# A change to a kernel

A Trainium2 kernel in Tile. Each change is traced through the code before it is run; then its result is given, and at the end why.

## The inputs

From the reference program:

~~~python
kernel_name = 'mk_gnn_preln_d2_gnn_r16_5e939a'
~~~

The reference program's inputs, by name, type and shape:

~~~text
x: float32 [6250, 256]
src: int32 [106250]
dst: int32 [106250]
edge_type_8: int32 [106250]
L0_gnn_W_rel: float32 [3, 8, 256, 256]
L0_gnn_W_root: float32 [3, 256, 256]
L0_gnn_bias: float32 [3, 256]
L1_gnn_Wv: float32 [256, 256]
L1_gnn_bv: float32 [256]
L1_gnn_wq: float32 [256]
L1_gnn_bq: float32 []
L1_gnn_wk: float32 [256]
L1_gnn_bk: float32 []
~~~

## The kernel

This version passes the check below. Parts that the changes do not touch are left out, as marked.

~~~python
import math
from contextlib import ExitStack
import concourse.bass as bass
import concourse.tile as tile
from concourse import mybir
from concourse.bass import ds
from concourse.masks import make_identity
from concourse._compat import with_exitstack
F32 = mybir.dt.float32
BF16 = mybir.dt.bfloat16
I32 = mybir.dt.int32
AF = mybir.ActivationFunctionType
ALU = mybir.AluOpType
AX = mybir.AxisListType
PSUM = bass.MemoryType.PSUM
DRAM = bass.MemoryType.DRAM
P = 128
KS = 19
NO_NODE = 1 << 20
MASKED = -1.0e30
FLOOR = -1.0e29
# ... lines 22 to 28 stand in the diff
GE = 4336
GK = 32
GP = 4
BUDGET = 8.5
STEP = 135
LEAD = 4
WIDE = 191
BITS = 6
OWN = 1024
MOVES = ((1 << BITS) - 1) * 8
def rows_bcast(src: bass.AP, n: int) -> bass.AP:
    return bass.AP(tensor=src.tensor, offset=src.offset, ap=[[0, P], [1, n]])
def nodes_before(e: int, mean: float) -> tuple[int, int]:
    wander = SPREAD * math.sqrt(mean - 1.0) / mean**1.5 * math.sqrt(e)
    return (max(math.floor(e / mean - wander - 1.5), 0) if e else 0,
            math.ceil(e / mean + wander + 1.5) if e else 0)
def general_path(
# ... lines 46 to 61 left out
    spare: bass.AP,
    spare_rows: bass.AP,
):
    nc = tc.nc
    N, D = x.shape
    E = src.shape[0]
    L, R = w_rel.shape[0], w_rel.shape[1]
    KH = D // P
    NT = -(-N // P)
    BP = -(-E // (P * KS))
    EP = BP * KS
    NB = P * BP
    HX = D + 1
    groups = [list(range(g, min(g + 4, NT))) for g in range(0, NT, 4)]
    def rows(t: int) -> int:
        return min(P, N - t * P)
    consts = ctx.enter_context(tc.tile_pool(name="consts", bufs=1))
    dram = ctx.enter_context(tc.tile_pool(name="dram", bufs=1, space=DRAM))
    accp = ctx.enter_context(tc.tile_pool(name="accp", bufs=1))
# ... lines 81 to 87 left out
    etab = dram.tile([NB + P, 3 * KS], I32)
    xr = dram.tile([N, R * D], F32)
    hx = dram.tile([N, HX], F32)
    xr_rows = xr.rearrange("n (r e) -> (n r) e", e=D)
    first0 = consts.tile([1, NT], I32)
    first = consts.tile([1, NT], I32)
    span_i = consts.tile([1, 1], I32)
    with tc.tile_pool(name="prep", bufs=1) as prep, \
            tc.tile_pool(name="prep_ps", bufs=1, space=PSUM) as prep_ps:
        def load_edges(name: str, a: bass.AP, fill: int):
            s = prep.tile([P, EP], I32, name=name)
            nc.vector.memset(s, fill)
            full, rest = divmod(E, EP)
# ... lines 101 to 112 left out
        et = prep.tile([P, BP, 3, KS], I32)
        nc.vector.scalar_tensor_tensor(et[:, :, 0, :], src_s, float(R), typ_s,
                                       op0=ALU.mult, op1=ALU.add)
# ... lines 116 to 119 left out
        pad = prep.tile([P, 3 * KS], I32)
# ... lines 121 to 129 left out
        up = prep.tile([P, BP], F32)
        down = prep.tile([P, BP], F32)
        for t_, base, step, n, mult in ((begins, 0, P, NT, 0), (ends, P, P, NT, 0),
                                        (up, 1, 1, BP, BP), (down, NB, -1, BP, -BP)):
# ... lines 134 to 136 left out
        over_t = lambda a: a.unsqueeze(1).to_broadcast(shape)
        over_b = lambda a: a.unsqueeze(2).to_broadcast(shape)
# ... lines 139 to 144 left out
        nc.vector.tensor_tensor(key, has, over_t(up), ALU.mult)
# ... lines 146 to 154 left out
        nc.tensor.transpose(r_ps, k_max.to_broadcast([P, P]), ident)
        lo_r = prep.tile([1, NT], F32)
        nc.vector.tensor_scalar(lo_r, r_ps[0:1, NT:2 * NT], -1.0, float(NB),
                                op0=ALU.mult, op1=ALU.add)
# ... lines 159 to 162 left out
    span = nc.values_load(span_i, min_val=0, max_val=NB)
    acc = accp.tile([P, NT, D], F32)
    def windows(body):
        nc.vector.tensor_copy(first, first0)
        with tc.For_i(0, span, P):
            with tc.tile_pool(name="ewp", bufs=4) as ewp:
                for t in range(NT):
                    at = nc.sync.value_load(first[0:1, t:t + 1], min_val=0, max_val=NB)
                    ew = ewp.tile([P, 3 * KS], I32, name="ew")
                    nc.sync.dma_start(ew, etab[ds(at, P), :])
# ... lines 173 to 177 left out
    def gather(to: bass.AP, table: bass.AP, index: bass.AP):
        nc.gpsimd.indirect_dma_start(
            out=to, out_offset=None, in_=table,
            in_offset=bass.IndirectOffsetOnAxis(ap=index, axis=0))
    by_edge = [P, KS, P]
    nodes_b = iota_n.unsqueeze(1).to_broadcast(by_edge)
    def load_x(pool, ts: list[int]):
        xt = pool.tile([P, 4, D], F32, name="xt")
# ... lines 186 to 208 left out
    def relu_t(pool, ps_pool, a: bass.AP):
        pt = ps_pool.tile([P, KH, P], F32, name="pt", bufs=2)
# ... lines 211 to 215 left out
    with tc.tile_pool(name="weights", bufs=2) as wp:
        def load_weights(l: int):
            wr = wp.tile([P, KH, R, D], F32, name="wr")
            for k in range(KH):
                nc.sync.dma_start(
                    wr[:, k], w_rel[l, :, k * P:(k + 1) * P, :].rearrange("r p e -> p r e"))
            wo = wp.tile([P, KH, D], F32, name="wo")
            nc.sync.dma_start(wo, w_root[l].rearrange("(k p) e -> p k e", p=P))
            bb = wp.tile([P, D], F32, name="bb")
            nc.sync.dma_start(bb, rows_bcast(bias[l], D))
            return wr, wo, bb
        def transform(pool, ps_pool, t: int, ht: bass.AP, weights):
            wr, wo, bb = weights
            xs = pool.tile([P, R * D], F32, name="xs", bufs=1)
            for g in range(R // 2):
# ... lines 231 to 234 left out
                to = xs[:, 2 * g * D:(2 * g + 2) * D]
# ... lines 236 to 244 left out
        weights = load_weights(0)
        with tc.tile_pool(name="tw", bufs=2) as tw, \
                tc.tile_pool(name="tps", bufs=2, space=PSUM) as tps:
            for ts in groups:
                xt = load_x(tw, ts)
# ... lines 250 to 252 left out
        for l in range(L):
            if l + 1 < L:
                weights = load_weights(l + 1)
            with tc.tile_pool(name="sw", bufs=2) as sw, \
                    tc.tile_pool(name="sps", bufs=2, space=PSUM) as sps:
                def add_messages(t: int, ew, local):
                    msg = spare_rows[:, :KS, :]
                    for j in range(KS):
                        gather(msg[:, j, :], xr_rows, ew[:, j:j + 1])
                    hot = sw.tile(by_edge, F32, name="hot")
# ... lines 263 to 270 left out
            if l + 1 < L:
                with tc.tile_pool(name="tw", bufs=2) as tw, \
                        tc.tile_pool(name="tps", bufs=2, space=PSUM) as tps:
# ... lines 274 to 281 left out
    for to, of in ((bv_s, bv), (wq_s, wq), (wk_s, wk)):
# ... lines 283 to 285 left out
    for to, of in ((bq_s, bq), (bk_s, bk)):
# ... lines 287 to 294 left out
    with tc.tile_pool(name="hw", bufs=3) as hw, \
            tc.tile_pool(name="hps", bufs=2, space=PSUM) as hps:
        for ts in groups:
            xt = load_x(hw, ts)
# ... lines 299 to 318 left out
    with tc.tile_pool(name="aw", bufs=2) as aw, \
            tc.tile_pool(name="aps", bufs=2, space=PSUM) as aps:
# ... lines 321 to 399 left out
):
    nc = tc.nc
    N, D = x.shape
    E = src.shape[0]
    L, R = w_rel.shape[0], w_rel.shape[1]
    KH = D // P
    HX = D + 1
    NT = -(-N // P)
    NG = E // GE
    REST = E - NG * GE
    KR = -(-math.ceil(REST * (1 - N / E) + 4) // P) if REST else 0
    NC = NG * GK + KR
    PB = GP * GK
    NB = -(-NC // PB)
    NW = -(-(NC - LAST) // CW) + 1
# ... lines 415 to 417 left out
    sizes = [k for _, n, _, k in runs for _ in range(n)]
    first_c = [sum(sizes[:t]) for t in range(NW)]
    NA = -(-CW // PART)
    mean = NC * P / N
    near = [(nodes_before(P * k, mean)[0], nodes_before(P * k + P, mean)[1]) for k in range(PART)]
    far = [nodes_before(P * PART * a, mean) for a in range(NA)]
# ... lines 424 to 427 left out
    spans = {n: P if n > PART else P // 2 for n in ranges}
# ... lines 429 to 431 left out
    WMAX = R * max(b - a for a, b in near)
    WMAX_W = max(b - a for n in ranges for a, b in ranges_w[n])
# ... lines 434 to 436 left out
    keep = ctx.enter_context(tc.tile_pool(name="keep", bufs=1))
    dram = ctx.enter_context(tc.tile_pool(name="tables", bufs=1, space=DRAM))
# ... lines 439 to 445 left out
    tab = [dram.tile([N + P, 3 * D], BF16, name=f"tab{i}") for i in range(L)]
    hx = dram.tile([N + P, HX], F32, name="hx")
    xa = dram.tile([N + P, D], F32, name="xa")
    src_t = keep.tile([P, NC], I32)
    seg = keep.tile([P, NC], F32)
    seg_p = keep.tile([P, NW], F32)
# ... lines 452 to 456 left out
    base_i = keep.tile([1, NW], I32)
    part_i = keep.tile([1, NA, NW], I32)
# ... lines 459 to 469 left out
    raws = ctx.enter_context(tc.tile_pool(name="raws", bufs=1, side="right")).tile(
# ... lines 471 to 487 left out
    nw = first.enter_context(tc.tile_pool(name="nw", bufs=4))
    xts = []
    def load_x(eng):
        ts = groups[len(xts)]
        xt = nw.tile([P, 4, D], F32, name="xt", bufs=7)
# ... lines 493 to 502 left out
    def statistics(g: int):
        n = len(groups[g])
        xt = xts[g]
# ... lines 506 to 544 left out
    def high(g: int):
        n = len(groups[g])
        xt = xts[g]
# ... lines 548 to 553 left out
    def less(g: int, part: int):
        n = len(groups[g])
        xt, hml = xts[g][:, :n, :], ready[g]
# ... lines 557 to 594 left out
    with tc.tile_pool(name="prep", bufs=1) as prep, \
            tc.tile_pool(name="prep_ps", bufs=1, space=PSUM) as prep_ps, \
            tc.tile_pool(name="moves", bufs=1, space=PSUM) as mps:
        WL = WIDE + 2
        LB = NG // GP
        def load_edges(name: str, a: bass.AP, front: int, fill: int, eng):
# ... lines 601 to 603 left out
            def load(to: bass.AP, g: int, i: int, dims):
                at = a.offset + g * GE + i * STEP - LEAD
# ... lines 606 to 634 left out
        for _ in range(2):
# ... lines 636 to 638 left out
        for _ in range(5):
# ... lines 640 to 680 left out
        diag = prep.tile([PB, NB, PB], F32)
# ... lines 682 to 692 left out
        ahead = prep.tile([PB, NB, WIDE], I32)
        word = prep.tile([PB, NB, WIDE], I32)
        nxt = prep.tile([PB, NB, WIDE], I32, name="nxt")
        some = prep.tile([PB, NB, WIDE], I32, name="some")
# ... lines 697 to 703 left out
        def compact(bs: slice):
# ... lines 705 to 740 left out
            for k in range(BITS):
                m = mps.tile([PB, 4, WIDE], I32, name="m")
                s_, n1 = 1 << k, n - (1 << k)
# ... lines 744 to 758 left out
        def turned(name: str, only: int | None = None):
            for b in range(0, NB, 4) if only is None else [only]:
                pt = prep_ps.tile([P, 4 * PB], F32, name="turn", bufs=3)
# ... lines 762 to 767 left out
        def tables():
# ... lines 769 to 800 left out
            nc.vector.tensor_scalar_mul(seg_b, b_ps, float(R))
            yield 1.5
            over = prep.tile([PB, NB, P], F32, name="part", bufs=2).rearrange("p b c -> p (b c)")[:, :NC]
            for (at, l_v, n), (_, d_v, _), (_, sg_v, _), (_, st_v, _), (_, o_v, _) in zip(
                    by_window(loc), by_window(dst_t), by_window(seg), by_window(seg_t),
                    by_window(over)):
                shape = [P, at.stop - at.start, n]
                nc.vector.scalar_tensor_tensor(
                    l_v, d_v, 1.0 / R, base_b[:, at].unsqueeze(2).to_broadcast(shape),
                    op0=ALU.mult, op1=ALU.subtract)
                for k in range(0, n, PART):
                    z = min(k + PART, n)
                    nc.vector.tensor_tensor(
                        sg_v[:, :, k:z], st_v[:, :, k:z],
                        seg_b[:, k // PART, at].unsqueeze(2).to_broadcast(shape[:2] + [z - k]),
                        ALU.subtract)
                nc.vector.tensor_tensor(sg_v, sg_v, lows[n].unsqueeze(1).to_broadcast(shape),
                                        ALU.subtract)
                nc.vector.tensor_tensor(o_v, sg_v, wides[n].unsqueeze(1).to_broadcast(shape),
# ... lines 820 to 822 left out
            nc.vector.memset(seg_p[:, 0:1], -1.0)
            for at, view in in_front(dst_t):
                nc.vector.scalar_tensor_tensor(loc_p[:, at], view, 1.0 / R, base_b[:, at],
                                               op0=ALU.mult, op1=ALU.subtract)
            for at, view in in_front(seg_t):
                nc.vector.tensor_tensor(seg_p[:, at], view, seg_b[:, 0, at], ALU.subtract)
# ... lines 829 to 831 left out
            counts = viol[:PB, 20:23]
# ... lines 833 to 836 left out
            def at_most(a: bass.AP, most: float):
                v = next(vs)
# ... lines 839 to 841 left out
            def at_least(a: bass.AP, least: float):
                v = next(vs)
                v = viol[:a.shape[0], v:v + 1]
                nc.vector.tensor_reduce(v, a, AX.X if len(a.shape) == 2 else AX.XY, ALU.min)
                nc.vector.tensor_scalar(v, v, -1.0, least - 0.5, op0=ALU.mult, op1=ALU.add)
            def count_of():
                i = next(ns)
                return counts[:, i:i + 1]
            at_most(over, -1.0)
            scr = prep.tile([P, NC], F32, name="low_b")
            nc.vector.scalar_tensor_tensor(scr, seg, float(-4 * OWN), seg, op0=ALU.is_gt, op1=ALU.mult)
            at_least(scr, 0.0)
            yield 2.9
            least = prep.tile([PB, NB, WIDE + 1], F32, name="some")
# ... lines 856 to 859 left out
            nc.vector.tensor_scalar_add(counts, counts, -0.5)
            for rows_, bs in ((PB, slice(0, LB)), (NG % GP * GK + KR, slice(LB, LB + 1))):
                at_least(ahead[:rows_, bs, 0], float(OWN))
                at_most(ahead[:rows_, bs, WIDE - 1], float(OWN + (1 << BITS) - 1))
            end = GE - 1 - (GK - 1) * STEP + LEAD
            for rows_, bs in ((PB, slice(0, LB)), (NG % GP * GK, slice(LB, LB + 1))):
                if rows_:
                    t_ = prep.tile([PB, NB], F32, name="t_", bufs=2)
                    nc.vector.tensor_scalar(t_[:rows_, bs], ahead[:rows_, bs, end], -1.0,
                                            float(OWN + end - (P - 1)), op0=ALU.mult, op1=ALU.add)
# ... lines 870 to 872 left out
            if REST:
                at_most(first_d[:, LB:LB + 1], float(N - (REST - KR * P)))
            yield 1.5
            for a in range(1, NA):
                at_least(part_f[:, a, :NW - 1], float(far[a][0]))
                at_most(part_f[:, a, :NW - 1], float(far[a][1]))
            row = prep.tile([1, NW], F32)
            nc.vector.tensor_sub(row, front, base)
            at_most(row, -1.0)
            row = prep.tile([1, NW], F32)
            nc.vector.tensor_sub(row[:, :NW - 1], base[:, 1:], base[:, :NW - 1])
            at_most(row[:, :NW - 1], float(P))
            at_most(base[:, 0:1], 0.0)
            at_most(base[:, NW - 2:NW - 1], float(N - P))
            at_most(base[:, NW - 1:NW], float(N - 1))
            at_least(base[:, NW - 1:NW], float(N - spans[LAST]))
# ... lines 889 to 893 left out
            nc.tensor.transpose(bad_ps, bad.to_broadcast([P, P]), ident)
# ... lines 895 to 903 left out
            nc.vector.tensor_add(lane_w, lane, base_b[:, NW - 1:NW])
            nc.vector.tensor_copy(last_i, lane_w)
            nc.vector.tensor_scalar_min(lane_w, lane_w, float(N - 1))
            nc.vector.tensor_copy(last_c, lane_w)
            yield 0.4
        def index():
            for b in range(0, NB, 4):
# ... lines 911 to 914 left out
                for pt, cs in turned("src", b):
                    nc.vector.tensor_scalar_min(src_t[:, cs], pt, float(N - 1))
                for t in range(NW):
                    if cs.start <= first_c[t] + raw_k[t][0] < cs.stop:
                        gather_raw(raws[:, t, 0, :], t, 0)
                yield 0.4
            for name in ("at", "rel", "own"):
# ... lines 922 to 924 left out
        work = index()
        for g in range(by_act):
            pass_on(g, work, BUDGET)
        for _ in work:
            pass
    more = ctx.enter_context(tc.tile_pool(name="more", bufs=1, side="right")).tile(
        [P, MORE, 1, D], F32)
    for t in range(MORE):
        gather_raw(more[:, t, 0, :], t, 1)
    def raw_rows(t: int, j: int) -> bass.AP:
        return (more if j else raws)[:, t]
    for g in range(by_act, len(groups) + 3):
        pass_on(g, iter(()), 0.0)
    first.close()
    def ordered_path():
        cst = path.enter_context(tc.tile_pool(name="cst", bufs=1))
        cps = path.enter_context(tc.tile_pool(name="cps", bufs=1, space=PSUM))
        up = cps.tile([P, WMAX], F32)
        nc.vector.tensor_copy(up, up_s)
        k_n = cst.tile([P, NW], F32)
        loops = cst.tile([P, NW, P], BF16)
# ... lines 946 to 954 stand in the diff
            nc.vector.scalar_tensor_tensor(first, after[0:1, 0:1], 0.0, base[:, t:t + 1],
                                           op0=ALU.mult, op1=ALU.add)
            return nc.sync.value_load(first[0:1, 0:1], min_val=0,
                                      max_val=N - P if t < NW - 1 else N - 1)
# ... lines 959 to 965 stand in the diff
            one = s.enter_context(tc.tile_pool(name="ones", bufs=1))
            gps = s.enter_context(tc.tile_pool(name="gps", bufs=2, space=PSUM))
            ops = s.enter_context(tc.tile_pool(name="ops", bufs=1, space=PSUM))
            AHEAD = 5
            FROM, UPTO = 2, CW - 3
# ... lines 971 to 997 stand in the diff
                for (w, b, _, _), w_of, b_of in zip(heads, (wq, wk), (bq, bk)):
                    nc.sync.dma_start(w, rows_bcast(w_of, D))
                    nc.sync.dma_start(b, rows_bcast(b_of, 1))
            def turn_heads():
# ... lines 1002 to 1009 stand in the diff
                            accum_out=col[:, h:h + 1])
                        nc.vector.tensor_scalar(diag[:, h, :], ident, col[:, h:h + 1], None,
                                                op0=ALU.mult)
                        nc.tensor.matmul(pt[:, h, :], ones_p, diag[:, h, :], start=(h == 0),
                                         stop=(h == KH - 1), skip_group_check=True)
                    nc.scalar.copy(u, pt.rearrange("p h f -> p (h f)"))
                    nc.vector.scalar_tensor_tensor(scr, bv_s, 1.0, w, op0=ALU.mult, op1=ALU.mult,
                                                   accum_out=c)
                    nc.vector.tensor_add(c, c, b)
            def norm_split(msg: bass.AP, xr: bass.AP):
                mv, std = moments(rp, xr, 1)
                yield
                nc.vector.reciprocal(std[:, :1], std[:, :1])
                rstd = std
                v = xr[:, 0, :]
                nc.vector.tensor_scalar(v, v, mv[:, 0, 0:1], rstd[:, 0:1], op0=ALU.subtract,
                                        op1=ALU.mult)
                nc.scalar.activation(msg[:, 0, :], v, AF.Relu)
                yield
                nc.vector.scalar_tensor_tensor(v, v, 0.0, msg[:, 0, :], op0=ALU.max,
                                               op1=ALU.subtract)
                nc.scalar.copy(msg[:, 1, :], v)
                yield
                nc.vector.tensor_sub(msg[:, 2, :], v, msg[:, 1, :])
                yield
            def count_loops(t: int):
                n = sizes[t]
                c0 = first_c[t]
                width = max(hi - lo for lo, hi in ranges_w[n])
                rel = op.tile([P, CW], F32, name="rel")
                nc.vector.tensor_sub(rel[:, :n], loc[:, c0:c0 + n], lows_n[n])
                hot = op.tile([P, CW, WMAX_W], BF16, name="hot_n")
                nc.vector.tensor_tensor(
# ... lines 1043 to 1049 stand in the diff
                                     skip_group_check=True)
                    if k % 2:
                        yield
                nc.scalar.copy(loops[:, t, :spans[n]], pl[:, :spans[n]])
                yield
# ... lines 1055 to 1061 stand in the diff
                                         ident_b[:m, :m], start=(k == 0 and i == 0),
                                         stop=(k == KH - 1 and i == 2), skip_group_check=True)
                nc.scalar.copy(x_t[:, :, :m], pt[:, :, :m])
                if m == P:
                    nc.scalar.copy(ag[:, :, :, P:], zeros)
                yield x_t
                for r in range(R):
                    nc.vector.scalar_tensor_tensor(
                        ag[:, :, r, :m], loops[:, t, :m].unsqueeze(1).to_broadcast([P, KH, m]),
                        float(r + 1), x_t[:, :, :m], op0=ALU.is_equal, op1=ALU.mult)
                    if r % 3 == 2:
                        yield x_t
            def evacuate(bank, ag: bass.AP, at, m: int):
# ... lines 1075 to 1088 stand in the diff
                po = ops.tile([P, D], F32, name="po")
                done = 0
                for i in range(parts):
                    upto = len(todo) * (i + 1) // parts
                    for r, h in todo[done:upto]:
                        if r < R:
                            nc.tensor.matmul(po[:m], ag[:, h, r, :m], wr[:, h, r, :],
                                             start=(r == 0 and h == 0), stop=False,
                                             skip_group_check=True)
                        else:
                            nc.tensor.matmul(po[:m], x_t[:, h, :m], wo[:, h, :], start=False,
                                             stop=(h == KH - 1), skip_group_check=True)
                    done = upto
                    yield
                v = rp.tile([P, D], F32, name="v")
                nc.vector.tensor_add(v[:m], po[:m], bb[:m])
                if not last:
                    hml = rp.tile([P, 3, D], BF16, name="hml")
# ... lines 1107 to 1110 left out
                    nc.scalar.copy(hml[:m, 1, :], v[:m])
                    yield
                    nc.vector.tensor_sub(hml[:m, 2, :], v[:m], hml[:m, 1, :])
                    nc.sync.dma_start(tab[l + 1][ds(at, m), :],
                                      hml[:m].rearrange("p s d -> p (s d)"))
                    return
                x1 = rp.tile([P, 1, D], F32, name="x1")
                nc.vector.scalar_tensor_tensor(x1[:m, 0, :], v[:m], 0.0, x0[:m], op0=ALU.max,
                                               op1=ALU.add)
                mv, rstd = moments(rp, x1, 1, m)
                nc.sync.dma_start(xa[ds(at, m), :], x1[:m, 0, :])
                yield
                nc.vector.reciprocal(rstd[:m, :1], rstd[:m, :1])
                shift = rp.tile([P, 1], F32, name="shift")
                nc.vector.scalar_tensor_tensor(shift[:m], mv[:m, 0, 0:1], -1.0, rstd[:m, 0:1],
                                               op0=ALU.mult, op1=ALU.mult)
                row = rp.tile([P, HX], F32, name="row")
                nc.scalar.activation(row[:m, :D], x1[:m, 0, :], AF.Relu, bias=shift[:m],
                                     scale=rstd[:m, 0:1])
                yield
                scr = rp.tile([P, D], F32, name="scr")
                qk = rp.tile([P, 2], F32, name="qk")
                for c, (_, _, u, off) in enumerate(heads):
                    nc.vector.scalar_tensor_tensor(scr[:m], row[:m, :D], 1.0, u[:m], op0=ALU.mult,
                                                   op1=ALU.mult, accum_out=qk[:m, c:c + 1])
                    to = k_n[:m, t:t + 1] if c else row[:m, D:HX]
                    nc.vector.tensor_add(to, qk[:m, c:c + 1], off[:m])
                    if c == 0:
                        nc.sync.dma_start(hx[ds(at, m), :], row[:m])
            order = [(t, k) for t in range(NW) for k in range(sizes[t])]
            for _ in count_loops(0):
                pass
            in_hand = count_loops(1)
# ... lines 1144 to 1261 stand in the diff
            cp = s.enter_context(tc.tile_pool(name="logits", bufs=2))
            rp = s.enter_context(tc.tile_pool(name="rows2", bufs=2))
            aps = s.enter_context(tc.tile_pool(name="aps", bufs=1, space=PSUM))
            NE = CW + 2
            ahead = None
            for t in range(NW):
                n, m = sizes[t], spans[sizes[t]]
                refs = [] if ahead is None else [(ahead, loc_p[:, t:t + 1])]
                for k in range(n):
                    c = first_c[t] + k
                    msg = mp.tile([P, HX], F32, name="head")
                    gather(msg, hx, src_t[:, c:c + 1])
                    refs.append((msg, loc[:, c:c + 1]))
                ahead = refs[-1][0]
                mine = rp.tile([P, HX], F32, name="mine")
                refs.append((mine, lane))
                chunks = [list(range(g, min(g + 4, len(refs)))) for g in range(0, len(refs), 4)]
                sm = rp.tile([P, 8], F32, name="sm")
                k2 = sm[:m, 0:1]
                k1 = k_n[:m, t:t + 1]
                nc.vector.tensor_scalar_mul(k2, k1, SLOPE)
                c_t = cp.tile([P, NE * P], F32, name="c")
                tops = rp.tile([P, 4], F32, name="tops")
                for g, js in enumerate(chunks):
                    pq = aps.tile([P, 4, P], F32, name="pq", bufs=3)
                    for i, j in enumerate(js):
                        other = ep.tile([P, P], F32, name="other")
                        nc.vector.tensor_scalar(other[:, :m], up[:, :m], refs[j][1], None,
                                                op0=ALU.not_equal)
                        if j == 0:
                            at = at_base(t, other)
                            xt = rp.tile([P, D], F32, name="xt")
                            nc.sync.dma_start(xt[:m], xa[ds(at, m), :])
                            nc.vector.tensor_add(xt[:m], xt[:m], bv_s[:m])
                            nc.sync.dma_start(mine, hx[ds(at, P), :])
# ... lines 1297 to 1300 left out
                    flat = pq[:m, :len(js), :].rearrange("p j e -> p (j e)")
                    to = c_t[:m, js[0] * P:(js[-1] + 1) * P]
                    nc.scalar.activation(to, flat, AF.Identity, scale=SLOPE, bias=k2)
                    nc.vector.tensor_reduce(tops[:m, g:g + 1], flat, AX.X, ALU.max)
                    nc.vector.scalar_tensor_tensor(to, flat, k1, to, op0=ALU.add, op1=ALU.max)
# ... lines 1306 to 1308 left out
                nc.vector.tensor_scalar(m2, top, SLOPE, k2, op0=ALU.mult, op1=ALU.add)
                nc.vector.scalar_tensor_tensor(neg, top, k1, m2, op0=ALU.add, op1=ALU.max)
# ... lines 1311 to 1314 left out
                for g, js in enumerate(chunks):
                    pe = aps.tile([P, 4, P], F32, name="pe", bufs=2)
                    for i, j in enumerate(js):
# ... lines 1318 to 1320 left out
                    if g % 2:
                        nc.scalar.copy(ex[:, :len(js), :m], pe[:, :len(js), :m])
                    else:
                        nc.vector.tensor_copy(ex[:, :len(js), :m], pe[:, :len(js), :m])
                    for i, j in enumerate(js):
                        for h in range(KH):
                            nc.tensor.matmul(
                                pf[:, h, :m], refs[j][0][:, h * P:(h + 1) * P], ex[:, i, :m],
                                start=(j == 0 and h == 0),
                                stop=(j == len(refs) - 1 and h == KH - 1), skip_group_check=True)
                fs = rp.tile([P, KH, P], F32, name="fs")
                nc.scalar.copy(fs[:, :, :m], pf[:, :, :m])
# ... lines 1333 to 1338 left out
                y = rp.tile([P, D], F32, name="y")
                nc.vector.scalar_tensor_tensor(y[:m], po[:m], inv, xt[:m], op0=ALU.mult,
                                               op1=ALU.add)
                if t < NW - 1:
                    nc.sync.dma_start(out[ds(at, m), :], y[:m])
                else:
                    nc.gpsimd.indirect_dma_start(
                        out=out, out_offset=bass.IndirectOffsetOnAxis(ap=last_i[:m], axis=0),
                        in_=y[:m], in_offset=None, bounds_check=N - 1, oob_is_err=False)
    unordered = nc.values_load(bad_i, min_val=0, max_val=1)
# ... lines 1349 to 1351 left out
    with cmp.Else():
        with ExitStack() as path:
            general_path(path, tc, x, src, dst, edge_type, w_rel, w_root, bias, wv, bv, wq, bq,
                         wk, bk, out, raws[:, :, 0, :], more[:, :, 0, :])
_INS = ["x", "src", "dst", "edge_type_8", "L0_gnn_W_rel", "L0_gnn_W_root", "L0_gnn_bias",
        "L1_gnn_Wv", "L1_gnn_bv", "L1_gnn_wq", "L1_gnn_bq", "L1_gnn_wk", "L1_gnn_bk"]
def kernel(**inputs):
# ... lines 1359 to 1365 left out
    for name in _INS:
# ... lines 1367 to 1370 left out
        args.append(nc.dram_tensor(f"in_{name}_dram", a.shape, _mybir.dt.from_np(a.dtype),
# ... lines 1372 to 1378 left out
~~~

## The check

Each version is built for the chip and then run in the instruction-level simulator with its race detector on. The run must end, and the outputs must be finite and agree with the reference within bounds. A version can fail by a data race, a semaphore race, a deadlock, NaN or inf, wrong values, a read of memory that it has not written, or a refusal by the build. The simulator fills memory that was never written with NaN and refuses most reads of bytes that still belong to an earlier tile. Tile gives a tile its slot at its first write; tiles of one tag take their slots in the order in which the code first writes them, while other ready work may be reordered; a deadlock over slots is found when the kernel is built.

## Change 1, to the kernel above

~~~diff
--- before.py
+++ after.py
@@ -22,7 +22,7 @@
 EPS = 1e-5
 SLOPE = 0.2
 CW = 14
-LAST = 5
+LAST = 12
 MORE = 20
 PART = 5
 SPREAD = 4.25
@@ -946,9 +946,9 @@
         wv_s = cst.tile([P, KH, D], F32)
         bv_s = cst.tile([P, D], F32)
         bs = path.enter_context(tc.tile_pool(name="bs", bufs=3))
-        def gather(to: bass.AP, table: bass.AP, index: bass.AP):
+        def gather(to: bass.AP, table: bass.AP, index: bass.AP, upto: int = N):
             nc.gpsimd.indirect_dma_start(
-                out=to, out_offset=None, in_=table[:N, :],
+                out=to, out_offset=None, in_=table[:upto, :],
                 in_offset=bass.IndirectOffsetOnAxis(ap=index, axis=0))
         def at_base(t: int, after: bass.AP):
             first = bs.tile([1, 1], I32, name="first")
@@ -959,7 +959,7 @@
         with ExitStack() as s:
             s.enter_context(tc.manual_schedule())
             wp = s.enter_context(tc.tile_pool(name="weights", bufs=1))
-            mp = s.enter_context(tc.tile_pool(name="msgs", bufs=23))
+            mp = s.enter_context(tc.tile_pool(name="msgs", bufs=22))
             op = s.enter_context(tc.tile_pool(name="hots", bufs=2))
             ap_ = s.enter_context(tc.tile_pool(name="aggs", bufs=2))
             rp = s.enter_context(tc.tile_pool(name="rows", bufs=1))
@@ -971,27 +971,85 @@
             STEPS = UPTO + 3
             RAW = 6
             heads = []
+            W_ROWS = KH * R + KH + 1
+            spare = [raws[:, i, 0, :] for i in range((L - 1) * W_ROWS, NW)]
             for name in ("q", "k"):
-                heads.append([one.tile([P, D], F32, name=f"w{name}"),
-                              one.tile([P, 1], F32, name=f"b{name}"),
-                              one.tile([P, D], F32, name=f"u{name}"),
-                              one.tile([P, 1], F32, name=f"c{name}")])
+                heads.append([spare.pop(), one.tile([P, 1], F32, name=f"b{name}"),
+                              spare.pop(), one.tile([P, 1], F32, name=f"c{name}")])
             zeros = one.tile([P, KH, R, LANES - P], F32)
             nc.vector.memset(zeros, 0.0)
             ones_p = one.tile([P, P], F32)
             nc.vector.memset(ones_p, 1.0)
             ident_b = one.tile([P, P], BF16)
             nc.vector.tensor_copy(ident_b, ident)
+            LATE = N - P
+            EARLY = sizes[0] - 1
+            parts_e = [range(a, min(a + PART, EARLY)) for a in range(0, EARLY, PART)]
+            src_f = one.tile([P, EARLY], F32)
+            nc.vector.tensor_scalar_add(src_f, src_t[:, :EARLY], float(-LATE))
+            known = one.tile([P, EARLY], F32)
+            nc.vector.tensor_single_scalar(known, src_f, -0.5, op=ALU.is_le)
+            src_e = one.tile([P, EARLY], I32)
+            nc.vector.tensor_tensor(src_e, src_t[:, :EARLY], known, ALU.mult)
+            seg_e = one.tile([P, EARLY], F32)
+            nc.vector.scalar_tensor_tensor(seg_e, seg[:, :EARLY], 1e6, known, op0=ALU.add,
+                                           op1=ALU.mult)
+            nc.vector.tensor_scalar_add(seg_e, seg_e, -1e6)
+            late = one.tile([P, len(parts_e), P * R // 2], BF16)
+            def count_late(a: int):
+                ks = parts_e[a]
+                n, k0, k1 = len(ks), ks[0], ks[-1] + 1
+                oh = mp.tile([P, 3, D], BF16, name="msg").rearrange("p s d -> p (s d)")
+                oh = oh[:, :n * P].rearrange("p (k m) -> p k m", k=n)
+                nc.vector.tensor_tensor(
+                    oh, up[:, :P].unsqueeze(1).to_broadcast([P, n, P]),
+                    src_f[:, k0:k1].unsqueeze(2).to_broadcast([P, n, P]), ALU.is_equal)
+                hot = {}
+                for j in range(0, n, 3):
+                    js = range(j, min(j + 3, n))
+                    width = R * max(hi - lo for lo, hi in ranges[sizes[0]][k0 + j:k0 + js.stop])
+                    to = mp.tile([P, 3, D], BF16, name="msg")[:, :len(js), :width]
+                    nc.vector.tensor_tensor(
+                        to, up[:, :width].unsqueeze(1).to_broadcast([P, len(js), width]),
+                        seg[:, k0 + j:k0 + js.stop].unsqueeze(2).to_broadcast([P, len(js), width]),
+                        ALU.is_equal)
+                    hot.update((i, to[:, i - j, :]) for i in js)
+                bank = ops.tile([P, P * R // 2], F32, name="pl")
+                for j, k in enumerate(ks):
+                    lo, hi = ranges[sizes[0]][k]
+                    nc.tensor.matmul(bank[:, R * lo:R * hi], oh[:, j, :], hot[j][:, :R * (hi - lo)],
+                                     start=(j == 0), stop=(j == n - 1), skip_group_check=True)
+                nc.scalar.copy(late[:, a, :R * hi], bank[:, :R * hi])
+            def add_late(a: int, xl, ag: bass.AP):
+                m = ranges[sizes[0]][parts_e[a][-1]][1]
+                at = None if a == 0 else part_of(0, a)
+                for h, name in zip(range(KH), ("pl", "pt")):
+                    bank = ops.tile([P, P * R // 2], F32, name=name)
+                    for s_ in range(3):
+                        nc.tensor.matmul(bank[:, :R * m], xl[:, s_, h * P:(h + 1) * P],
+                                         late[:, a, :R * m], start=(s_ == 0), stop=(s_ == 2))
+                    to = ag[:, h, :, :m] if at is None else ag[:, h, :, ds(at, m)]
+                    nc.vector.tensor_tensor(
+                        to, to, bank[:, :R * m].rearrange("p (n r) -> p r n", r=R), ALU.add)
+            def part_of(t: int, a: int):
+                return nc.vector.value_load(part_i[0:1, a, t:t + 1], min_val=far[a][0],
+                                            max_val=far[a][1])
             def load_weights(l: int):
-                wr = wp.tile([P, KH, R, D], F32, name="wr")
+                if l == 0:
+                    wr = wp.tile([P, KH, R, D], F32, name="wr")
+                    wo = wp.tile([P, KH, D], F32, name="wo")
+                    bb = wp.tile([P, D], F32, name="bb")
+                else:
+                    i = (l - 1) * W_ROWS
+                    wr = raws[:, i:i + KH * R, 0, :].rearrange("p (k r) d -> p k r d", k=KH)
+                    wo = raws[:, i + KH * R:i + KH * R + KH, 0, :]
+                    bb = raws[:, i + KH * R + KH, 0, :]
                 for k in range(KH):
                     nc.sync.dma_start(
                         wr[:, k], w_rel[l, :, k * P:(k + 1) * P, :].rearrange("r p e -> p r e"))
-                wo = wp.tile([P, KH, D], F32, name="wo")
                 nc.sync.dma_start(wo, w_root[l].rearrange("(k p) e -> p k e", p=P))
-                bb = wp.tile([P, D], F32, name="bb")
                 nc.sync.dma_start(bb, rows_bcast(bias[l], D))
-                return wr, wo, bb
+                weights[l] = wr, wo, bb
             def load_head():
                 nc.sync.dma_start(wv_s, wv.rearrange("(k p) e -> p k e", p=P))
                 nc.sync.dma_start(bv_s, rows_bcast(bv, D))
@@ -1002,8 +1060,9 @@
                 for w, b, u, c in heads:
                     scr = rp.tile([P, D], F32, name="scr")
                     col = rp.tile([P, KH], F32, name="col")
-                    diag = rp.tile([P, KH, P], F32, name="x_t", bufs=2)
-                    pt = ops.tile([P, KH, P], F32, name="pt")
+                    diag = spare.pop().rearrange("p (k f) -> p k f", k=KH)
+                    pt = ops.tile([P, P * R // 2], F32, name="pt")[:, :KH * P].rearrange(
+                        "p (k f) -> p k f", k=KH)
                     for h in range(KH):
                         nc.vector.scalar_tensor_tensor(
                             scr, wv_s[:, h, :], 1.0, w, op0=ALU.mult, op1=ALU.mult,
@@ -1043,7 +1102,7 @@
                     hot[:, :n, :width], up[:, :width].unsqueeze(1).to_broadcast([P, n, width]),
                     rel[:, :n].unsqueeze(2).to_broadcast([P, n, width]), ALU.is_equal)
                 yield
-                pl = ops.tile([P, P], F32, name="pl")
+                pl = ops.tile([P, P * R // 2], F32, name="pl")[:, :P]
                 for k, (lo, hi) in enumerate(ranges_w[n]):
                     nc.tensor.matmul(pl[:, lo:hi], own[:, c0 + k:c0 + k + 1].to_broadcast([P, P]),
                                      hot[:, k, :hi - lo], start=(k == 0), stop=(k == n - 1),
@@ -1055,7 +1114,8 @@
             def own_rows(t: int, xt: bass.AP, ag: bass.AP):
                 m = spans[sizes[t]]
                 x_t = rp.tile([P, KH, P], F32, name="x_t", bufs=2)
-                pt = ops.tile([P, KH, P], F32, name="pt")
+                pt = ops.tile([P, P * R // 2], F32, name="pt")[:, :KH * P].rearrange(
+                        "p (k f) -> p k f", k=KH)
                 for k in range(KH):
                     for i in range(3):
                         nc.tensor.matmul(pt[:, k, :m], xt[:m, i, k * P:(k + 1) * P],
@@ -1075,14 +1135,14 @@
                 to = ag[:, :, :, :m] if at is None else ag[:, :, :, ds(at, m)]
                 nc.vector.tensor_tensor(
                     to, to, bank[:, :, :R * m].rearrange("p h (n r) -> p h r n", r=R), ALU.add)
-            def finish(l: int, at, x_t: bass.AP, x0, ag: bass.AP, weights, t: int):
-                wr, wo, bb = weights
+            def finish(l: int, at, x_t: bass.AP, x0, ag: bass.AP, t: int):
+                wr, wo, bb = weights[l]
                 m = spans[sizes[t]]
                 last = l + 1 == L
                 if last and x0 is None:
                     x0 = rp.tile([P, D], F32, name="x0")
                     nc.sync.dma_start(x0, x[ds(at, P), :])
-                for _ in range(FROM):
+                for _ in range(FROM if t or l == 0 else FROM + len(parts_e)):
                     yield
                 parts = UPTO - FROM
                 todo = [(r, h) for r in range(R) for h in range(KH)] + [(R, h) for h in range(KH)]
@@ -1144,118 +1204,133 @@
             next(in_hand)
             raw_m = {}
             made = []
+            weights = {}
+            hots: list[tuple[bass.AP, bass.AP | None]] = []
+            def make_hots():
+                l, i = divmod(len(hots), NC)
+                t, k = order[i]
+                n = min(2, sizes[t] - k)
+                hot_p = None
+                if k == 0 and t > 0:
+                    hot_p = op.tile([P, R], BF16, name="hot_p", bufs=3)
+                    nc.vector.tensor_scalar(hot_p, up[:, :R], seg_p[:, t:t + 1], None,
+                                            op0=ALU.is_equal)
+                if l and t == 0 and k < EARLY:
+                    n = min(n, EARLY - k)
+                    of = seg_e
+                else:
+                    of = seg
+                width = R * max(hi - lo for lo, hi in ranges[sizes[t]][k:k + n])
+                pair = op.tile([P, 2, WMAX], BF16, name="hots", bufs=5)
+                nc.vector.tensor_tensor(
+                    pair[:, :n, :width], up[:, :width].unsqueeze(1).to_broadcast([P, n, width]),
+                    of[:, i:i + n].unsqueeze(2).to_broadcast([P, n, width]), ALU.is_equal)
+                for j in range(n):
+                    hots.append((pair[:, j, :], hot_p if j == 0 else None))
+            while len(hots) < AHEAD:
+                make_hots()
+            unfinished = []
+            to_copy = []
+            own_of = {}
+            bank = part_at = ag = x0 = x_t = rows_of = counts = xl = ag_e = None
+            def load_own(l: int, t: int):
+                at = nc.sync.value_load(base_i[0:1, t:t + 1], min_val=0 if t < NW - 1 else LATE,
+                                        max_val=N - P if t < NW - 1 else N - 1)
+                xt = rp.tile([P, 3, D], BF16, name="xt", bufs=2)
+                nc.sync.dma_start(xt.rearrange("p s d -> p (s d)"), tab[l][ds(at, P), :])
+                own_of[l, t] = (at, xt)
+            def add(bank, msg, hot, lo: int, hi: int, begin: bool):
+                for h in range(KH):
+                    for s_ in range(3):
+                        nc.tensor.matmul(
+                            bank[:, h, lo:hi], msg[:, s_, h * P:(h + 1) * P],
+                            hot[:, :hi - lo], start=(begin and s_ == 0), stop=False,
+                            skip_group_check=True)
+            load_own(0, 0)
+            load_weights(0)
             for l in range(L):
-                hots: list[tuple[bass.AP, bass.AP | None]] = []
-                def make_hots():
-                    i = len(hots)
-                    t, k = order[i]
-                    n = min(2, sizes[t] - k)
-                    hot_p = None
-                    if k == 0 and t > 0:
-                        hot_p = op.tile([P, R], BF16, name="hot_p", bufs=3)
-                        nc.vector.tensor_scalar(hot_p, up[:, :R], seg_p[:, t:t + 1], None,
-                                                op0=ALU.is_equal)
-                    width = R * max(hi - lo for lo, hi in ranges[sizes[t]][k:k + n])
-                    pair = op.tile([P, 2, WMAX], BF16, name="hots", bufs=5)
-                    nc.vector.tensor_tensor(
-                        pair[:, :n, :width], up[:, :width].unsqueeze(1).to_broadcast([P, n, width]),
-                        seg[:, i:i + n].unsqueeze(2).to_broadcast([P, n, width]), ALU.is_equal)
-                    for j in range(n):
-                        hots.append((pair[:, j, :], hot_p if j == 0 else None))
-                while len(hots) < AHEAD:
-                    make_hots()
                 ahead = None
-                unfinished = []
-                to_copy = []
-                bank = part_at = ag = x0 = x_t = rows_of = counts = None
-                own_of = {}
-                def load_own(t: int):
-                    at = nc.sync.value_load(base_i[0:1, t:t + 1], min_val=0,
-                                            max_val=N - P if t < NW - 1 else N - 1)
-                    m = spans[sizes[t]]
-                    xt = rp.tile([P, 3, D], BF16, name="xt", bufs=2)
-                    nc.sync.dma_start(xt[:m].rearrange("p s d -> p (s d)"),
-                                      tab[l][ds(at, m), :])
-                    own_of[t] = (at, xt)
-                load_own(0)
-                weights = load_weights(l)
-                if l == L - 1:
-                    load_head()
                 for i, (t, k) in enumerate(order):
                     n = sizes[t]
                     final = t == NW - 1
                     lo, hi = ranges[n][k]
+                    early = l > 0 and t == 0 and k < EARLY
                     if k == 0:
-                        at, xt = own_of.pop(t)
+                        at, xt = own_of.pop((l, t))
                         ag = ap_.tile([P, KH, R, LANES], F32, name="ag")
                         rows_of = own_rows(t, xt, ag)
                         counts = in_hand
                         if l == 0 and t + 2 < NW:
                             in_hand = count_loops(t + 2)
                         if l == L - 1 and final:
-                            x0 = one.tile([P, D], F32, name="x0_last")
+                            x0 = spare.pop()
                             gather(x0, x, last_c)
+                        if l == 0 and t in (NW - 16, NW - 8):
+                            load_weights(1 if t == NW - 16 else 2)
+                        if l == L - 1 and t == 0:
+                            load_head()
                     if k % PART == 0:
                         bank = gps.tile([P, KH, P * R // 2], F32, name="bank")
-                    def add(msg, hot, lo: int, hi: int, begin: bool):
-                        for h in range(KH):
-                            for s_ in range(3):
-                                nc.tensor.matmul(
-                                    bank[:, h, lo:hi], msg[:, s_, h * P:(h + 1) * P],
-                                    hot[:, :hi - lo], start=(begin and s_ == 0), stop=False,
-                                    skip_group_check=True)
                     if l == 0 and k in raw_k[t]:
                         msg = raw_m.pop(k)
                     else:
                         msg = mp.tile([P, 3, D], BF16, name="msg")
-                        gather(msg.rearrange("p s d -> p (s d)"), tab[l], src_t[:, i:i + 1])
-                    if len(hots) < min(i + AHEAD, len(order)):
+                        to = msg.rearrange("p s d -> p (s d)")
+                        if early:
+                            gather(to, tab[l], src_e[:, i:i + 1], LATE)
+                        else:
+                            gather(to, tab[l], src_t[:, i:i + 1])
+                    if len(hots) < min(l * NC + i + AHEAD, L * NC):
                         make_hots()
-                    hot, hot_p = hots[i]
+                    hot, hot_p = hots[l * NC + i]
                     if hot_p is not None:
-                        add(ahead, hot_p, 0, R, True)
-                    add(msg, hot, R * lo, R * hi, k % PART == 0 and hot_p is None)
+                        add(bank, ahead, hot_p, 0, R, True)
+                    add(bank, msg, hot, R * lo, R * hi, k % PART == 0 and hot_p is None)
                     ahead = msg
                     for c in to_copy:
                         evacuate(*c)
                     to_copy = []
                     if k % PART == 0:
-                        part_at = None if k == 0 else nc.vector.value_load(
-                            part_i[0:1, k // PART, t:t + 1], min_val=far[k // PART][0],
-                            max_val=far[k // PART][1])
+                        part_at = None if k == 0 else part_of(t, k // PART)
                     if k % PART == PART - 1 or k == n - 1:
                         to_copy.append((bank, ag, part_at, hi))
+                    if l == 0 and final and k % 3 == 1 and k // 3 < len(parts_e):
+                        count_late(k // 3)
+                    if l and t == 0 and k == n - 1:
+                        xl = rp.tile([P, 3, D], BF16, name="xl")
+                        nc.sync.dma_start(xl.rearrange("p s d -> p (s d)"), tab[l][LATE:N, :])
+                        ag_e = ag
+                    if l and t == 1 and 0 <= k - FROM < len(parts_e):
+                        add_late(k - FROM, xl, ag_e)
                     if l == 0:
                         for j, r in enumerate(raw_k[t]):
                             if k == max(r - RAW, 0):
                                 raw_m[r] = op.tile([P, 3, D], BF16, name="raw_m", bufs=2)
                                 made.append(norm_split(raw_m[r], raw_rows(t, j)))
                         for f in list(made):
-                            for _ in range(2 if final else 1):
-                                if next(f, "done") == "done":
-                                    made.remove(f)
-                                    break
+                            if next(f, "done") == "done":
+                                made.remove(f)
                         if k == CW - 4:
                             next(in_hand, None)
                         if k:
                             next(counts, None)
                     for _ in range(0 if k == 0 else 2 if final else 1):
                         x_t = next(rows_of, x_t)
-                    if k == CW // 2 and not final:
-                        load_own(t + 1)
-                    for _ in range(-(-STEPS // (n - 1)) if final else 1):
+                    for _ in range(2 if final or early else 1):
                         for f in list(unfinished):
                             if next(f, "done") == "done":
                                 unfinished.remove(f)
-                    if l == L - 1 and i == CW // 2:
+                    if k == CW // 2 and (not final or l + 1 < L):
+                        load_own(l + final, 0 if final else t + 1)
+                    if l == L - 1 and t == 1 and k == CW // 2:
                         turn_heads()
                     if k == n - 1:
-                        unfinished.append(finish(l, at, x_t, x0, ag, weights, t))
-                for c in to_copy:
-                    evacuate(*c)
-                for f in unfinished:
-                    for _ in f:
-                        pass
+                        unfinished.append(finish(l, at, x_t, x0, ag, t))
+            for c in to_copy:
+                evacuate(*c)
+            for f in unfinished:
+                for _ in f:
+                    pass
         with ExitStack() as s:
             mp = s.enter_context(tc.tile_pool(name="heads", bufs=48))
             ep = s.enter_context(tc.tile_pool(name="edges", bufs=6))
~~~

### Trace

1. Hunks in order. `LAST` goes 5 to 12: it feeds `NW`, `sizes`, `spans`, `ranges`. `gather` gains `upto`. Pool `msgs` drops 23 to 22. Head tiles and diagonals move into slices of `raws` (`spare`). New `one` tiles are `src_f`, `known`, `src_e`, `seg_e`, `late`. New functions `count_late` and `add_late` use `msg`, `pl` and `pt`. Weights of layers 1 and 2 move into `raws`. `pl` and `pt` take the shape `[P, P*R//2]`. `finish` waits longer for window 0 of layers above 0. The layer loop becomes continuous: `hots`, `unfinished`, `to_copy`, `own_of` cross layers, and early gathers read only `table[:LATE]`.

2. `LAST`. `spans = {n: P if n > PART else P // 2}` gives 128 for 12. The guard `at_least(base[:, NW - 1:NW], float(N - spans[LAST]))` is then base >= N-128 = `LATE`, exactly the new `min_val` in `load_own`. An input that breaks it goes to the general path. The last window's write reaches at most row N-1+127, and the tables have N+P rows. The code of `runs`, `ranges` and the pad rows of `tab[0]` is left out.

3. Does an early gather see unfinished rows? Layer 1, t=0, k=0..12 reads `table[:LATE]`. Rows below `LATE` come from windows up to NW-2, since the last starts at `LATE` or later. NW-2's `finish` is appended at its last k. In the final window two calls run per k: calls 1-2 are `FROM`, 3-11 are nine parts, 12-14 end in the DMA, so the write is issued by about k=6. The first early gather comes after it in code order, and Tile orders the read after the write.

4. Are late sources counted once? `known` is 1 for src < `LATE`. `src_e` sends the others to row 0, and `seg_e` makes them -1e6, so their one-hot is zero; the integers stay under 2^24, exact in fp32. `count_late` compares `up[:, :P]` with `src_f` = src - `LATE`, 0..127 only for late sources. The product of `oh` and `hot` is counts per (late row, node and type), small integers that bf16 holds. `add_late` multiplies by `tab[l][LATE:N]` in its three bf16 parts. Chunk 13 is outside `EARLY` and uses the full table, so window 1's `ahead` is complete too.

5. The `xl` load at t=0, k=13: the previous layer's last `finish` gets two calls per early k, so its roughly 13 calls are spent by k=6 or 7. Its write precedes both `xl` and the full gather of chunk 13. Closed.

6. `pl` has one slot. Does `count_late` at final k=1, 4, 7 cut into an open `count_loops`? During window t, `counts` is the generator of t+1. At NW-2 it is that of NW-1, and `if l == 0 and t + 2 < NW` leaves `in_hand` the same object. It needs about eight calls for n=12: one at NW-3, then k=1.. in NW-2. It is exhausted before the final window, so no `pl` is open. In layers above 0 it does not run at all, so `add_late` finds `pl` free. Every `pt` use is written and read within one call.

7. Written bits in `count_late`: `start=(j == 0)` clears the bits of the whole bank. The Trainium skill's PSUM page has later non-starting matmuls overwrite clear columns and add to set ones, so a sweep of overlapping ranges is right. `late[:, a, :R * hi]` is copied, and `add_late` reads the same hi. Both VectorE forms have a single PSUM input (`up`, or `bank`), legal by that page. PSUM use: with two 512-float halves, `gps` holds four banks, `up` one, and `pl`, `pt`, `po` three: eight in all, as before the change.

8. Window 0 of layer 1: is `ag_e` read before the late sums? `finish` yields 2+3 calls (parts 0-4, 5-9, 10-12), at t=1 k=0..4. `add_late` runs at k=2, 3, 4, before the generator step in each iteration. The first part reads `ag` at k=5. The last bank of t=0 is evacuated at t=1, k=0. Parts end at call 14, k=13, if window 1 has 14 chunks. `ag` of t=2 is first written at t=2, k=1, so two slots suffice.

9. `x0` in the last layer has one slot. Window 0's call 15 (t=2, k=0) reads it. Window 1's first call, which writes the next `x0`, is in the same iteration but later in the list `unfinished`. The order holds, tightly, and rests on window 1 having 14 chunks; `runs` is not shown. `po` of window 0 is read in call 15 too, before window 1 opens its own at k=2.

10. `hots`: near the early end the tiles are the pair 10-11, singles 12 and 13, then 14-15. At i=12 the pair 16-17 is made: live are 12, 13, 14-15, 16-17, four of five slots. Pairs do not cross the layer end, since n is capped by `sizes[t] - k`. At the layer end the final bank is evacuated at next t=0, k=0, ahead of the first part that reads `ag`.

11. `raws`. Weights take 19 rows per layer when KH=2 and R=8: rows 0-18 loaded at NW-16, 19-37 at NW-8. `norm_split` of window t ends within t, so this needs NW-8 > 37 or Tile orders a load over live data; NW is not worked out here. `spare` needs seven rows: four for heads, two diagonals, one `x0`. Heads are loaded at the last layer, after every raw row is consumed. Layer 0's weights stay in `wp`, and `finish` picks `weights[l]`, so the last window of layer 0 gets its own.

12. `msg` reuse by `count_late`: `oh` needs 640 of 768 elements. `hot` holds three widths within D; the width comes from `ranges`, left out, and about 24 nodes times 8 fits 256. Three extra tiles of 22 are freed in code order. SBUF: `late` and `xl` add about 4.5 KiB, while four head tiles, `x0_last` and one `msg` slot give back about 6.5 KiB.

13. `raw_m` in the final window now advances one step per k: started at r-6, done at r-2, read at r. With twelve chunks that suffices unless `raw_k`, unseen, is below four.

14. Weighing: no fault is found in the printed lines. The riskiest new access is the early gather beside the last window's write, closed by `table[:upto, :]` with `LATE` and the guard on base. What remains is NW against `raws`, not worked out, and `runs`, unseen. The forecast is a pass.

Verdict before the run: it passes the check (chance of passing: 77 in 100).

### Result

The version passed the check. It also gave the right result on a Trainium2 chip.

## Why change 1 passed

A near version deadlocked:

~~~text
DeadlockException: Deadlock detected!
Tile x_t_30971 (needed by I-30974, InstTensorScalarPtr from kernel.py::1055) is waiting for a slot of tag 'x_t' (without tag= or offset=, a tile's tag is its name) of pool 'rows' (bufs=2); all of that tag's slots are held by x_t_30565, x_t_30814.
[cut]
~~~

From that version to this one (the hunks that bear on the fault; 5 others are left out):

~~~diff
--- before.py
+++ after.py
@@ -1047,6 +1061,7 @@
                     scr = rp.tile([P, D], F32, name="scr")
                     col = rp.tile([P, KH], F32, name="col")
-                    diag = rp.tile([P, KH, P], F32, name="x_t", bufs=2)
-                    pt = ops.tile([P, KH, P], F32, name="pt")
+                    diag = spare.pop().rearrange("p (k f) -> p k f", k=KH)
+                    pt = ops.tile([P, P * R // 2], F32, name="pt")[:, :KH * P].rearrange(
+                        "p (k f) -> p k f", k=KH)
                     for h in range(KH):
                         nc.vector.scalar_tensor_tensor(
~~~

The easiest place to break was `turn_heads()`, which now runs at `l == L - 1 and t == 1 and k == CW // 2`. Window 0's `finish` there waits `FROM + len(parts_e)` = 5 calls, then spends nine on its parts. The last part, which alone reads `x_t`, is call 14, at t=1, k=13. Window 1's `x_t` is written from t=1, k=1 and read by its own `finish` in t=2. So at k=7 both slots of `x_t` are live.

The near version's `diag = rp.tile([P, KH, P], F32, name="x_t", bufs=2)` asks there for a third. The message names that tag, `bufs=2` and an InstTensorScalarPtr, which fits `nc.vector.tensor_scalar(diag...)`. The holders `x_t_30565` and `x_t_30814` are likely windows 0 and 1. The reads that release them stand later in the code, inside `tc.manual_schedule()`, so the build found a deadlock and no program existed.

Here `diag = spare.pop().rearrange(...)` uses a raw row, which needs no slot. The passing kernel has the old `diag` line, but called it at `i == CW // 2`, in window 0, after each layer drained `unfinished`; only one `x_t` was live. The rule, that a tile needs a free slot at its first write, comes from the statement of Tile under "The check", and the message confirms it.

The trace in hindsight. The forecast was right, but no step reached the deciding place. Step 8 timed window 0's last part at "call 14, k=13" and checked `ag` only; the same timing shows both `x_t` slots busy at `turn_heads`. Step 11 counted "two diagonals" in `spare` without asking why they had moved. Steps 2, 8, 9, 12 and 13 lean on left-out values: `runs`, `ranges` and `raw_k`; step 11 leans on `NW`, which it did not work out. The pass settles, for the tested inputs, step 13's doubt about `raw_k`, step 11's about `NW` and steps 8 and 9's about window 1's length, as far as each could fail the check.

To carry over. When a change delays a consumer across a window or moves a helper call to a later window, count the live tiles of every tag the helper allocates, including tags borrowed by name, at the new call point.
